# A change to a kernel

A Trainium2 kernel in raw Bass. Each change is traced through the code before it is run; then its result is given, and at the end why.

## The inputs

From the reference program:

~~~python
kernel_name = 'mk_decoder_preln_d2_seqx_r8_b9bcc6'
~~~

The reference program's inputs, by name, type and shape:

~~~text
x: float32 [4, 512, 128]
ctx_1024: float32 [4, 77, 128]
mask_BxS2_bf0: bool [4, 77]
L0_attn_W_qkv: float32 [3, 16, 8, 128]
L0_attn_W_o: float32 [128, 128]
L0_xattn_Wq: float32 [128, 1024]
L0_xattn_Wk: float32 [128, 1024]
L0_xattn_Wv: float32 [128, 1024]
L0_xattn_Wo: float32 [1024, 128]
L0_xattn_ln_g: float32 [128]
L0_xattn_ln_b: float32 [128]
L0_ffn_w_gate: float32 [128, 8]
L0_ffn_w_g: float32 [8, 128, 176]
L0_ffn_w_u: float32 [8, 128, 176]
L0_ffn_w_d: float32 [8, 176, 128]
L1_attn_Wq: float32 [128, 128]
L1_attn_Wkv: float32 [256, 128]
L1_attn_Wproj: float32 [128, 128]
L1_attn_bproj: float32 [128]
L1_xattn_Wk: float32 [128, 128]
L1_xattn_Wv: float32 [128, 128]
L1_xattn_bv: float32 [128]
L1_xattn_Wq: float32 [128, 128]
L1_xattn_bq: float32 [128]
L1_xattn_Wo: float32 [128, 128]
L1_xattn_bo: float32 [128]
L1_ffn_keys: float32 [16, 128]
L1_ffn_w1: float32 [16, 512, 128]
L1_ffn_b1: float32 [16, 512]
L1_ffn_w2: float32 [16, 128, 512]
L1_ffn_b2: float32 [16, 128]
L1_ffn_rw: float32 [16, 128]
L1_ffn_rb: float32 [16]
~~~

## The kernel

This version passes the check below. Parts that the changes do not touch are left out, as marked.

~~~python
from contextlib import ExitStack
import numpy as np
import concourse.bass as bass
from concourse import mybir
F32, BF16, F16 = mybir.dt.float32, mybir.dt.bfloat16, mybir.dt.float16
F32R = mybir.dt.float32r
U8, I32 = mybir.dt.uint8, mybir.dt.int32
BYTES = {F32: 4, F32R: 4, BF16: 2, F16: 2}
ALU = mybir.AluOpType
ACT = mybir.ActivationFunctionType
AX = mybir.AxisListType
P = 128
B, S, D = 4, 512, 128
T = S // P
H = 16
DK = D // H
S2 = 77
DH = 64
VW = 96
E0, M0, K0 = 8, 176, 2
E1, M1, K1 = 16, 512, 4
MT0 = E0 * M0 // P
FT1 = M1 // P
WRING = 3
EPS = 1e-5
CAP = 30.0
NEG = -1e30
GRID = 16.0
MAGIC = 1536.0
QLO, QHI = MAGIC - 128.0, MAGIC + 127.0
VHALF = T * H * (P + DK) // 2
VSTRIDE = H * (P + DK)
UNITS = T * H
SLOTS = 2
ROUNDS = B // SLOTS
STAGES = "ABCDEF"
PIECES = {st: {} for st in STAGES}
def _place(stage, step, *piece):
    PIECES[stage].setdefault(step, []).append(piece)
FIRST = [("A", 0, "T"), ("A", 0, "Q"), ("A", 0, "K"), ("A", 0, "V")]
# ... lines 41 to 49 left out
for _s in range(SLOTS):
    _place("A", 84 + 6 * _s, "E", _s, "kv")
    _place("A", 87 + 6 * _s, "E", _s, "fold")
for _n, _p in enumerate("TQKV"):
    _place("A", 42 + 4 * _n, "A", 1, _p)
_place("A", 100, "B", 0, "T")
_place("B", 10, "B", 1, "T")
_place("B", 27, "C", 0, "T")
_place("B", 28, "C", 0, "gate")
_place("B", 30, "C", 0, "gate2")
_place("B", 33, "C", 0, "gateT")
_place("C", 4, "C", 1, "T")
_place("C", 5, "C", 1, "gate")
_place("C", 6, "C", 1, "gate2")
_place("C", 9, "C", 1, "gateT")
_place("C", 14, "C", 0, "Y")
_place("C", 16, "D", 0, "xq")
_place("C", 17, "D", 0, "T")
_place("C", 18, "D", 0, "Q")
_place("C", 19, "D", 0, "K")
_place("C", 20, "D", 0, "V")
_place("C", 26, "C", 1, "Y")
for _n, _p in enumerate("TQKV"):
    _place("D", 30 + 3 * _n, "D", 1, _p)
_place("D", 26, "D", 1, "xq")
for _i, _p in ((86, "T"), (87, "scores"), (88, "exp"), (89, "probs"), (90, "turn"), (91, "out")):
    _place("D", _i, "E", 0, _p)
for _i, _p in ((104, "T"), (104, "x2"), (105, "gate"), (108, "gate2"), (113, "gateT")):
    _place("D", _i, "F", 0, _p)
for _i, _p in ((3, "T"), (4, "scores"), (5, "exp"), (6, "probs"), (7, "turn"), (8, "out")):
    _place("F", _i, "E", 1, _p)
for _i, _p in ((11, "T"), (11, "x2"), (12, "gate"), (14, "gate2"), (17, "gateT")):
    _place("F", _i, "F", 1, _p)
_place("F", 127, "F", 0, "Y")
_place("F", 135, "F", 1, "Y")
GROUPS = [(0, 0), (1, 0), (2, 0), (0, 1), (1, 1)]
for _e in range(3, E1):
    GROUPS += [(_e, 0), (_e - 1, 1)]
GROUPS.append((E1 - 1, 1))
ADDS = [sum(e > 0 for e, _ in GROUPS[:n]) for n in range(len(GROUPS) + 1)]
SPLIT_0 = (116, 118)
SPLITS = {2: (5, 6), 3: (19, 20)}
SPLITS.update({_e: (8 * _e - 9, 8 * _e - 7) for _e in range(4, E1)})
SPLIT_AT = {i: [(e, k) for e in SPLITS for k in range(2) if SPLITS[e][k] == i] for i in range(8 * E1)}
STEPS = {"A": 2 * UNITS + 10, "B": SLOTS * H + 8, "C": SLOTS * MT0 + 6, "D": 2 * UNITS + 13,
         "E": 0, "F": SLOTS * E1 * FT1 + 9}
ORDER = list(FIRST) + [p for st in STAGES for i in range(STEPS[st]) for p in PIECES[st].get(i, [])
                        if p[2] not in ("gate2", "xq", "x2", "exp", "probs")]
NTH = {p: n for n, p in enumerate(ORDER)}
assert len(NTH) == len(ORDER)
def ln_no(stage, s):
    if stage in "EF":
        return STAGES.index("E") * SLOTS + s * 2 + (stage == "F")
    return STAGES.index(stage) * SLOTS + s
CF, CB, FW, SW = {}, {}, {}, {}
def _columns(table, widths):
    at = 0
    for name, w in widths:
        table[name] = at
        at += w
    return at
CF_COLS = _columns(CF, [("ident", P), ("rope_q", S), ("rope_k", P), ("rope_ks", P), ("kcausal", P),
                        ("headmask", H), ("before", E1 * E1)])
CB_COLS = _columns(CB, [("ident", P), ("causal", P), ("spread0", MT0 * P), ("spread1", E1 * P)])
DSCALE = float(np.float32(DK ** -0.5)) / GRID
def constants():
# ... lines 116 to 133 left out
    put(f, CF, "before", np.tile((e[None, :] < e[:, None]).astype(np.float32).reshape(1, -1), (P, 1)))
# ... lines 135 to 141 left out
FIRST_COLS = _columns(FW, [("wA", 3 * D), ("wAo", D), ("lnB", 2)])
SMALL_COLS = _columns(SW, [("wDraw", 4 * D), ("bpD", D), ("wE", 4 * D), ("bE", 2), ("boE", D), ("keysF", E1),
                           ("rwF", E1), ("rbF", E1), ("b1F", E1 * FT1), ("b2F", E1), ("wCgate", E0)])
def decoder(nc, x, ctx_tok_d, mask_t, const_f, const_b, w_first, w_small, b_wq, b_wk, b_wv, b_wo,
            c_g, c_u, c_d, f_w1, f_w2, out):
    with ExitStack() as stack:
        def sb(name, shape, dt=F32):
            return stack.enter_context(nc.sbuf_tensor(name, shape, dt))
        def sem(name):
            return stack.enter_context(nc.semaphore(name))
        bank = [stack.enter_context(nc.psum_tensor(f"bank{i}", [P, 512], F32)) for i in range(8)]
# ... lines 153 to 159 left out
        before = cf[:, CF["before"]:CF["before"] + E1 * E1].rearrange("p (e j) -> p e j", e=E1)
# ... lines 161 to 200 left out
        X = sb("X", [P, SLOTS, T, D])
# ... lines 202 to 208 left out
        C = sb("C", [P, SLOTS, D])
        Cn = sb("Cn", [P, SLOTS, D])
        CT = sb("CT", [P, SLOTS, P])
# ... lines 212 to 220 left out
        ssum = sb("ssum", [P, 2, H])
# ... lines 222 to 228 left out
        orin = sb("orin", [P, 8])
        Lg = sb("Lg", [P, T, E1])
        cmp1 = sb("cmp1", [P, T, E1, E1], BF16)
        cmp2 = sb("cmp2", [P, T, E1, E1], BF16)
        rank = sb("rank", [P, T, E1])
        gmax = sb("gmax", [P, T])
        gsub = sb("gsub", [P, T, E1])
# ... lines 236 to 240 left out
        GT = sb("GT", [P, SLOTS, S], BF16)
        xsq = sb("xsq", [P, D])
        x2 = sb("x2", [P, T])
# ... lines 244 to 259 left out
            def at(shape, dt):
                n = int(np.prod(shape[1:])) * BYTES[dt] // 4
                view = region[:, used[0]:used[0] + n]
                used[0] += n
                if dt not in (F32, F32R):
                    view = view.bitcast(dt)
                if len(shape) == 3:
                    view = view.rearrange("p (a b) -> p a b", b=shape[2])
                if len(shape) == 4:
                    view = view.rearrange("p (a b c) -> p a b c", b=shape[2], c=shape[3])
                return view
            return at
        ACF, BD, FA, FB, FC = 5632, 8192, 4096, 4096, 2048
        with ExitStack() as over:
            def sb_over(name, shape, dt=F32):
                return over.enter_context(nc.sbuf_tensor(name, shape, dt))
# ... lines 276 to 288 left out
        QT = at([P, SLOTS, S], F32)
        KT = at([P, SLOTS, S], F32)
# ... lines 291 to 301 left out
        acc = at([P, SLOTS, S], F32)
# ... lines 303 to 312 left out
        xq = at([P, S], BF16)
# ... lines 314 to 326 left out
        hh, hl, xTh = at([P, 3, S], F32R), at([P, 3, S], F32R), at([P, SLOTS, S], F32R)
        split_w = [[at([P, M1], F32R) for _ in range(4)] for at in (carver(weights_r0),)]
        at = carver(weights_r12)
        split_w += [[at([P, M1], F32R) for _ in range(4)] for _ in range(2)]
        w1h, w1l, w2h, w2l = zip(*split_w)
        ld_const, ld_x, ld_small = sem("ld_const"), sem("ld_x"), sem("ld_small")
        c_zeroed = sem("c_zeroed")
        ld_B, ld_C = sem("ld_B"), sem("ld_C")
        prep_dve, prep_act, prep_pool, prep_pe = sem("prep_dve"), sem("prep_act"), sem("prep_pool"), sem("prep_pe")
        names = """ld_w1 ld_w2 ld_c ld_next stored0 stored1 vec_step pool_step act_step stats_ready cstats_ready xn_ready
            cn_ready piece_full piece_free k_ready xq_ready dq_ready glog_ready gexp_ready gates_ready
            x2_ready pad_ready x_done v_clean
            a_qm a_vm a_s a_max a_exp a_pT a_ptc a_pv a_rexp a_rT a_rTc a_otn a_out a_xadd
            b_q b_qcs b_s b_tanh b_exp b_causal b_pv b_on b_ot b_otc b_out b_xadd
            c_g c_gub c_silu c_t c_hid c_y c_yc
            d_qm d_qmv d_vm d_s d_y16 d_y16v d_rin d_clip d_exp d_p4 d_pT d_ptc d_pv d_zq d_out d_xadd
            e_kq e_sub e_exp e_p
            f_whi f_wlo f_xl f_hi f_lo f_h f_gelu f_gb f_gbc f_dn f_acc f_sum""".split()
        rs = {n: sem(n) for n in names}
        vdiag = lambda t: t.rearrange("p t (h c) -> p t h c", c=P + DK)[:, :, :, 0:DK]
        def rounded(j):
            return (rs["d_y16v"], j // 3 + 1) if j % 3 == 2 else (rs["d_y16"], j + 1 - (j + 1) // 3)
        with nc.Block() as block:
            @block.sync
            def _(sp):
                sp.dma_start(cf[:], const_f).then_inc(ld_const, 16)
                sp.dma_start(cb[:], const_b).then_inc(ld_const, 16)
                sp.dma_start(first[:], w_first).then_inc(ld_const, 16)
                sp.dma_start(X[:], x[0]).then_inc(ld_x, 16)
                sp.wait_ge(c_zeroed, 1)
                sp.dma_start(C[0:S2], ctx_tok_d[0]).then_inc(ld_x, 16)
                sp.dma_start(small[:], w_small).then_inc(ld_small, 16)
                sp.dma_start(mask_w[:], mask_t).then_inc(ld_small, 16)
                for dst, src in ((wBq[:], b_wq), (wBk[:], b_wk), (wBv[:], b_wv), (wBo[:], b_wo)):
                    sp.dma_start(dst, src).then_inc(ld_B, 16)
                for dst, src in ((wCg[:], c_g), (wCu[:], c_u), (wCd[:], c_d)):
                    sp.dma_start(dst, src).then_inc(ld_C, 16)
                sp.wait_ge(ld_x, 32)
            @block.gpsimd
            def _(pool):
                nc.gpsimd.memset(masked_v[:, 0:VHALF], 0.0)
                nc.gpsimd.memset(Gs0[:], 0.0)
                nc.gpsimd.memset(Gs1[:], 0.0)
                nc.gpsimd.memset(Pe[:], 0.0).then_inc(prep_pool, 1)
            @block.vector
            def _(dve):
                nc.vector.memset(C[:], 0.0).then_inc(c_zeroed, 1)
                nc.vector.memset(masked_v[:, VHALF:2 * VHALF], 0.0)
                nc.vector.memset(Vx[:, :, DH + 1:VW], 0.0)
                nc.vector.memset(Vx[:, :, DH:DH + 1], 1.0)
                nc.vector.memset(ones[:], 1.0)
                nc.vector.memset(neghalf[:], -0.5)
                nc.vector.memset(neg8[:], -8.0)
                nc.vector.memset(padbias[:], NEG).then_inc(prep_dve, 1)
                dve.wait_ge(ld_small, 2 * 16)
                dve.wait_ge(prep_dve, 1)
                nc.vector.tensor_scalar(padbias[0:S2, :], mask_w[:].bitcast(U8), NEG, None, ALU.mult)
                nc.vector.tensor_tensor(keysq[:], keysF[:], keysF[:], ALU.mult)
                nc.vector.scalar_tensor_tensor(wFgate[:], keysF[:], 2.0, rwF[:], ALU.mult, ALU.add)
                nc.vector.tensor_scalar(bqE[:], ones[:], bE[:, 1:2], None, ALU.mult)
                nc.vector.tensor_scalar(wDh[:], wDraw[:], GRID, MAGIC, ALU.mult, ALU.add).then_inc(prep_dve, 1)
                dve.wait_ge(prep_dve, 2)
                nc.vector.tensor_scalar(wDh[:], wDh[:], QLO, QHI, ALU.max, ALU.min).then_inc(prep_dve, 1)
                dve.wait_ge(prep_dve, 3)
                nc.vector.tensor_scalar(wD[:], wDh[:], -MAGIC, None, ALU.add).then_inc(prep_dve, 1)
                dve.wait_ge(prep_pe, 1)
                nc.vector.tensor_tensor(cstF[:], rbF[:], bank[7][:, 0:E1], ALU.subtract).then_inc(prep_dve, 1)
            @block.tensor
            def _(pe):
                pe.wait_ge(prep_dve, 4)
                nc.tensor.matmul(bank[7][:, 0:E1], ones[:], keysq[:], start=True, stop=True).then_inc(prep_pe, 1)
            @block.scalar
            def _(act):
                act.wait_ge(ld_const, 48)
        def bf_bank(n):
            return bank[n][:].bitcast(BF16)
        with nc.Fori(0, ROUNDS) as rnd:
            with nc.Block() as block:
                @block.sync
                def _(sp):
                    for e in range(E1):
                        if e:
                            sp.wait_ge(rs["f_wlo"], 2 * e - 1)
                        sp.dma_start(w1F[:], f_w1[:, e * M1:e * M1 + M1]).then_inc(rs["ld_w1"], 16)
                        if e:
                            sp.wait_ge(rs["f_wlo"], 2 * e)
                        sp.dma_start(w2F[:], f_w2[:, e * M1:e * M1 + M1]).then_inc(rs["ld_w2"], 16)
                    sp.wait_ge(rs["piece_full"], NTH["B", 1, "ctx"] + 1)
                    sp.dma_start(C[0:S2], ctx_tok_d[rnd + 1]).then_inc(rs["ld_c"], 16)
                    for s in range(SLOTS):
                        sp.wait_ge(rs["x_done"], s + 1)
                        sp.dma_start(out[rnd * SLOTS + s], X[:, s]).then_inc(rs[f"stored{s}"], 16)
                    for s in range(SLOTS):
                        sp.wait_ge(rs[f"stored{s}"], 16)
                        sp.dma_start(X[:, s], x[rnd + 1, :, s]).then_inc(rs["ld_next"], 16)
                    sp.wait_ge(rs["ld_c"], 16)
                    sp.wait_ge(rs["ld_next"], 16 * SLOTS)
                @block.tensor
                def _(pe):
                    mm, tr = nc.tensor.matmul, nc.tensor.transpose
                    pe.wait_ge(ld_const, 48)
                    pe.wait_ge(ld_small, 2 * 16)
                    def piece(stage, s, name):
                        if (stage, s, name) not in NTH:
                            return
                        n = NTH[stage, s, name]
                        b7, b7h = bank[7], bf_bank(7)
                        if name == "T":
                            pe.wait_ge(*((rs["xq_ready"], s + 1) if stage == "D" else
                                         (rs["xn_ready"], ln_no(stage, s) + 1)))
                        if name == "ctx":
                            pe.wait_ge(rs["cn_ready"], s + 1)
                        if name in ("V0", "K0"):
                            pe.wait_ge(ld_B, 4 * 16)
# ... lines 441 to 444 left out
                        if name == "gateT":
                            pe.wait_ge(rs["gates_ready"], 2 * (stage == "F") + s + 1)
                        if name == "Y":
                            pe.wait_ge(*((rs["c_yc"], s + 1) if stage == "C" else
                                         (rs["f_sum"], ADDS[-3 + 2 * s])))
                        if stage == "D" and name == "Q":
                            pe.wait_ge(prep_dve, 4)
                        if n:
                            pe.wait_ge(rs["piece_free"], n)
                        if name == "T" and stage == "D":
                            for t in range(T):
# ... lines 456 to 512 left out
                    def pieces(stage, i):
                        for p in PIECES[stage].get(i, []):
                            piece(*p)
# ... lines 516 to 679 left out
                    NF = E1 * SLOTS * FT1
                    for i in range(STEPS["F"]):
# ... lines 682 to 697 left out
                                pe.wait_ge(rs["f_wlo"], 2 * e + 2)
                            pe.wait_ge(rs["f_lo"], j + 1)
                            if f == 0 and g >= 2:
                                pe.wait_ge(rs["f_acc"], g - 1)
                            wh, wl = w2h[e % WRING][:, f * P:f * P + P], w2l[e % WRING][:, f * P:f * P + P]
                            mm(bank[2 + g % 2][:], wh, hh[:, j % 3, :], start=(f == 0), stop=False)
                            mm(bank[2 + g % 2][:], wh, hl[:, j % 3, :], start=False, stop=False)
                            mm(bank[2 + g % 2][:], wl, hh[:, j % 3, :], start=False,
                               stop=(f == FT1 - 1)).then_inc(rs["f_dn"], 1)
                        j = i - 6
                        if 0 <= j < NF and j % FT1 == 0:
                            g = j // FT1
                            e, s = GROUPS[g]
                            if e == 0:
                                pe.wait_ge(rs["piece_free"], NTH["F", s, "gateT"] + 1)
                            if g >= 2:
                                pe.wait_ge(rs["f_gbc"], g - 1)
                            mm(bank[4 + g % 2][:], spread1[:, e * P:e * P + P], GT[:, s, :],
                               start=True, stop=True).then_inc(rs["f_gb"], 1)
                        pieces("F", i)
                @block.scalar
                def _(act):
                    av = nc.scalar.activation
                    def piece(stage, s, name):
# ... lines 722 to 724 left out
                        if name == "gate2":
                            act.wait_ge(rs["glog_ready"], 2 * (stage == "F") + s + 1)
                            E = E0 if stage == "C" else E1
                            av(gexp[:, :, 0:E], gsub[:, :, 0:E], ACT.Exp).then_inc(rs["gexp_ready"], 1)
                        elif name == "x2":
                            act.wait_ge(rs["xn_ready"], ln_no("F", s) + 1)
                            if s:
                                act.wait_ge(free, NTH["F", 0, "gate"] + 1)
                            for t in range(T):
                                if s or t:
                                    act.wait_ge(rs["x2_ready"], s * T + t)
                                av(xsq[:], xn[:, s, t, :], ACT.Square,
                                   accum_out=x2[:, t:t + 1]).then_inc(rs["x2_ready"], 1)
                        elif name == "T":
                            act.wait_ge(full, n + 1)
                            if stage == "B":
                                av(xnT[:, s, :], b7[:], ACT.Identity, bias=lnB[:, 1:2],
                                   scale=lnB[:, 0:1]).then_inc(free, 1)
                            elif stage == "D":
                                av(xqT[:], b7h[:, 0:S], ACT.Copy).then_inc(free, 1)
                            else:
                                if stage == "F":
                                    av(xTh[:, s, :], b7[:], ACT.Copy)
                                av(xnT[:, s, :], b7[:], ACT.Copy).then_inc(free, 1)
                        elif name in "QKV" and stage == "A":
                            act.wait_ge(full, n + 1)
                            if name == "V":
                                if s:
                                    act.wait_ge(rs["a_vm"], s)
                                av(Vtok[:].rearrange("p t d -> p (t d)"), b7[:], ACT.Copy).then_inc(free, 1)
                            else:
                                av((QT if name == "Q" else KT)[:, s, :], b7[:], ACT.Copy).then_inc(free, 1)
                        elif name in "QKV":
                            act.wait_ge(full, n + 1)
                            k = 3 * s + "QKV".index(name)
                            if k:
                                act.wait_ge(rs["dq_ready"], k)
                            av(ph[:], b7[:], ACT.Copy, bias=MAGIC, scale=1.0 / GRID).then_inc(free, 1)
                        elif name == "ctx":
                            act.wait_ge(full, n + 1)
                            av(CnT[:, s, :], b7[:, 0:P], ACT.Identity, bias=lnB[:, 1:2], scale=lnB[:, 0:1])
                            av(CT[:, s, :], b7[:, P:2 * P], ACT.Copy).then_inc(free, 1)
                        elif name in ("V0", "V1"):
                            act.wait_ge(full, n + 1)
# ... lines 769 to 789 left out
                    def pieces(stage, i):
                        for p in PIECES[stage].get(i, []):
                            piece(*p)
# ... lines 793 to 849 left out
                    def split_weight(e, k):
                        act.wait_ge(rs[f"ld_w{k + 1}"], 16 * (e + 1))
                        if e >= WRING:
                            act.wait_ge(rs["f_dn"], (GROUPS.index((e - WRING, 1)) + 1) * FT1)
                        av((w1h, w2h)[k][e % WRING], (w1F, w2F)[k][:], ACT.Copy).then_inc(rs["f_whi"], 1)
# ... lines 855 to 874 left out
                    for i in range(STEPS["F"]):
                        if i < SLOTS * E1 * FT1:
                            e, f = GROUPS[i // FT1][0], i % FT1
                            act.wait_ge(rs["f_h"], i + 1)
                            if i >= 2:
                                act.wait_ge(rs["f_lo"], i - 1)
                            av(hid1[:, i % 2, :], score[i % 3][:], ACT.Gelu, bias=b1F[:, e * FT1 + f:e * FT1 + f + 1]) \
                                .then_inc(rs["f_gelu"], 1)
                        for e, k in SPLIT_AT.get(i, []):
                            split_weight(e, k)
                        j = i - 7
                        if 0 <= j < SLOTS * E1 * FT1 and j % FT1 == 0:
                            q = j // FT1
                            act.wait_ge(rs["f_gb"], q + 1)
                            if q >= 2:
                                act.wait_ge(rs["f_acc"], q - 1)
                            av(GbS[:, q % 2, :], bank[4 + q % 2][:], ACT.Copy).then_inc(rs["f_gbc"], 1)
                        pieces("F", i)
                @block.vector
                def _(dve):
                    v = nc.vector
                    steps = [0]
                    def chain(ins):
                        steps[0] += 1
                        ins.then_inc(rs["vec_step"], 1)
                        dve.wait_ge(rs["vec_step"], steps[0])
                    def stats(s, tiles, signal):
                        for t in tiles:
                            last = v.bn_stats(st6[:, s, t, :], X[:, s, t, :])
                        chain(last)
                        for t in tiles:
                            last = v.bn_aggr(mv[:, s, t, :], st6[:, s, t, :])
                        if signal:
                            last.then_inc(rs["stats_ready"], 1)
                    def piece(stage, s, name):
                        b7 = bank[7]
                        n = NTH.get((stage, s, name))
                        full, free = rs["piece_full"], rs["piece_free"]
                        if stage == "B" and name[0] == "K":
# ... lines 914 to 918 left out
                            v.tensor_tensor(kt1[:], two(b7[:, 0:256]), rope_k, ALU.mult)
                            v.tensor_tensor(kt2[:], two(b7[:, 256:512]), rope_ks, ALU.mult).then_inc(free, 1)
                            dve.wait_ge(free, n + 1)
                            v.tensor_tensor(Kst[:, 2 * k:2 * k + 2, :], kt1[:], kt2[:],
                                            ALU.add).then_inc(rs["k_ready"], 1)
                            dve.wait_ge(rs["k_ready"], s * 8 + k + 1)
                        elif name == "xq":
                            dve.wait_ge(rs["xn_ready"], ln_no("D", s) + 1)
                            if s:
                                dve.wait_ge(full, NTH["D", 0, "T"] + 1)
                            chain(v.tensor_scalar(xh[:], xn[:, s].rearrange("p t d -> p (t d)"), GRID, MAGIC,
                                                  ALU.mult, ALU.add))
                            chain(v.tensor_scalar(xh[:], xh[:], QLO, QHI, ALU.max, ALU.min))
                            v.tensor_scalar(xq[:], xh[:], -MAGIC, None, ALU.add).then_inc(rs["xq_ready"], 1)
                            dve.wait_ge(rs["xq_ready"], s + 1)
                        elif stage == "D" and name in "QKV":
                            dve.wait_ge(free, n + 1)
                            chain(v.tensor_scalar(ph[:], ph[:], QLO, QHI, ALU.max, ALU.min))
                            dst = {"Q": QTd[:, s, :], "K": KTd[:, s, :],
                                   "V": Vq[:, s].rearrange("p t d -> p (t d)")}[name]
                            v.tensor_scalar(dst, ph[:], -MAGIC, None, ALU.add).then_inc(rs["dq_ready"], 1)
                            dve.wait_ge(rs["dq_ready"], 3 * s + "QKV".index(name) + 1)
                        elif name == "fold":
                            dve.wait_ge(rs["e_kq"], s + 1)
                            v.tensor_tensor(vpo[:, s, :], b7[:, P:2 * P], boE[:], ALU.add).then_inc(free, 1)
                        elif name == "scores":
                            sc = b7[:, 0:T * VW].rearrange("p (t c) -> p t c", c=VW)[:, :, 0:S2]
                            dve.wait_ge(full, n + 1)
                            chain(v.tensor_reduce(emax[:], sc, AX.X, ALU.max))
                            v.tensor_tensor(Pe[:, :, 0:S2], sc, emax[:].unsqueeze(2).broadcast_to([P, T, S2]),
                                            ALU.subtract).then_inc(rs["e_sub"], 1)
                            dve.wait_ge(rs["e_sub"], s + 1)
                            v.tensor_copy(orin[:, 0:1], emax[:, 0:1]).then_inc(free, 1)
                        elif name == "probs":
                            pr = Pe[:, :, 0:S2]
# ... lines 954 to 958 left out
                        elif name == "out":
                            dve.wait_ge(full, n + 1)
                            xs = X[:, s].rearrange("p t d -> p (t d)")
                            v.tensor_tensor(xs, xs, b7[:], ALU.add).then_inc(free, 1)
                            dve.wait_ge(free, n + 1)
                            stats(s, range(T), True)
                        elif name == "gate":
                            E = E0 if stage == "C" else E1
                            L = Lg[:, :, 0:E]
                            if stage == "F":
                                dve.wait_ge(rs["piece_free"], NTH["F", s, "T"] + 1)
                                dve.wait_ge(rs["x2_ready"], (s + 1) * T)
                                v.tensor_tensor(xTl[:, s, :], xnT[:, s, :], xTh[:, s, :], ALU.subtract) \
                                    .then_inc(rs["f_xl"], 1)
                            dve.wait_ge(full, n + 1)
                            if stage == "C":
                                v.tensor_copy(L, b7[:, 0:T * E].rearrange("p (t e) -> p t e", e=E)).then_inc(free, 1)
                            else:
                                for t in range(T):
                                    last = v.scalar_tensor_tensor(L[:, t, :], b7[:, t * E:t * E + E], x2[:, t:t + 1],
                                                                  cstF[:], ALU.subtract, ALU.add)
                                last.then_inc(free, 1)
                            dve.wait_ge(free, n + 1)
                            other = L.unsqueeze(2).broadcast_to([P, T, E, E])
                            own = L.unsqueeze(3).broadcast_to([P, T, E, E])
                            c1, c2 = cmp1[:, :, 0:E, 0:E], cmp2[:, :, 0:E, 0:E]
                            v.tensor_tensor(c1, other, own, ALU.is_gt)
                            v.tensor_reduce(gmax[:], L, AX.X, ALU.max)
                            chain(v.tensor_tensor(c2, other, own, ALU.is_equal))
                            v.tensor_tensor(gsub[:, :, 0:E], L, gmax[:].unsqueeze(2).broadcast_to([P, T, E]),
                                            ALU.subtract).then_inc(rs["glog_ready"], 1)
                            chain(v.tensor_tensor(c2, c2, before[:, 0:E, 0:E].unsqueeze(1).broadcast_to([P, T, E, E]),
                                                  ALU.mult))
                            chain(v.tensor_tensor(c1, c1, c2, ALU.add))
                            chain(v.tensor_reduce(rank[:, :, 0:E], c1, AX.X, ALU.add))
                        elif name == "gate2":
                            E, K, G = (E0, K0, Gs0) if stage == "C" else (E1, K1, Gs1)
                            q = 2 * (stage == "F") + s + 1
                            ge, gr = gexp[:, :, 0:E], gres[:, :, 0:E]
                            dve.wait_ge(rs["gexp_ready"], q)
                            chain(v.scalar_tensor_tensor(ge, rank[:, :, 0:E], float(K), ge, ALU.is_lt, ALU.mult))
                            chain(v.tensor_reduce(gsum[:], ge, AX.X, ALU.add))
                            chain(v.reciprocal(gsum[:], gsum[:]))
                            chain(v.tensor_tensor(gr, ge, gsum[:].unsqueeze(2).broadcast_to([P, T, E]), ALU.mult))
                            for k in range(3):
                                part = G[:, :, k * E:k * E + E]
                                ins = v.tensor_copy(part, gr)
                                if k < 2:
                                    chain(ins)
                                    chain(v.tensor_tensor(gr, gr, part, ALU.subtract))
                            ins.then_inc(rs["gates_ready"], 1)
                            dve.wait_ge(rs["gates_ready"], q)
                        elif name == "Y":
                            dve.wait_ge(full, n + 1)
                            xs = X[:, s].rearrange("p t d -> p (t d)")
                            v.tensor_tensor(xs, xs, b7[:], ALU.add).then_inc(free, 1)
                            dve.wait_ge(free, n + 1)
                            if stage == "C":
                                stats(s, range(T), True)
                            else:
                                v.tensor_copy(orin[:, 0:1], ssum[:, 0, 0:1]).then_inc(rs["x_done"], 1)
                    def pieces(stage, i):
                        for p in PIECES[stage].get(i, []):
                            piece(*p)
                    def split_weight(e, k):
                        dve.wait_ge(rs["f_whi"], 2 * e + k + 1)
                        v.tensor_tensor((w1l, w2l)[k][e % WRING], (w1F, w2F)[k][:], (w1h, w2h)[k][e % WRING],
                                        ALU.subtract).then_inc(rs["f_wlo"], 1)
                    v.tensor_copy(padbias_r[:], padbias[:, bass.ds(rnd * SLOTS, SLOTS)]).then_inc(rs["pad_ready"], 1)
                    for s in range(SLOTS):
                        stats(s, range(T), True)
                        chain(v.bn_stats(cst6[:, s, :], C[:, s, :]))
                        v.bn_aggr(cmv[:, s, :], cst6[:, s, :]).then_inc(rs["cstats_ready"], 1)
                    for p in FIRST:
                        piece(*p)
                    for i in range(STEPS["A"]):
                        if i in (0, UNITS + 4):
                            s = i // UNITS
                            dve.wait_ge(rs["piece_free"], NTH["A", s, "V"] + 1)
                            if s:
                                dve.wait_ge(rs["a_pv"], UNITS)
# ... lines 1040 to 1079 left out
                    for i in range(STEPS["B"]):
# ... lines 1081 to 1086 left out
                        if j >= 0 and j % 2 == 1 and j < SLOTS * H:
# ... lines 1088 to 1091 left out
                            O = [bank[3 + k][:, 0:4 * VW].rearrange("p (a c) -> p a c", c=VW) for k in range(2)]
# ... lines 1093 to 1190 left out
                    for i in range(STEPS["F"]):
                        j = i - 1
                        if 0 <= j < SLOTS * E1 * FT1:
                            dve.wait_ge(rs["f_hi"], j + 1)
                            if j >= 3:
                                dve.wait_ge(rs["f_dn"], j - 2)
                            v.tensor_tensor(hl[:, j % 3, :], hid1[:, j % 2, :], hh[:, j % 3, :], ALU.subtract) \
                                .then_inc(rs["f_lo"], 1)
                        for e, k in SPLIT_AT.get(i, []):
                            split_weight(e, k)
                        j = i - 8
                        if 0 <= j < SLOTS * E1 * FT1 and j % FT1 == 0:
                            q = j // FT1
                            e, s = GROUPS[q]
                            dve.wait_ge(rs["f_dn"], (q + 1) * FT1)
                            dve.wait_ge(rs["f_gbc"], q + 1)
                            dst = ytmp[:] if e else acc[:, s, :]
                            if ADDS[q]:
                                dve.wait_ge(rs["f_sum"], ADDS[q])
                            v.scalar_tensor_tensor(dst, bank[2 + q % 2][:], b2F[:, e:e + 1], GbS[:, q % 2, :],
                                                   ALU.add, ALU.mult).then_inc(rs["f_acc"], 1)
                        j = i - 9
                        if 0 <= j < SLOTS * E1 * FT1 and j % FT1 == 0:
                            q = j // FT1
                            e, s = GROUPS[q]
                            if e:
                                dve.wait_ge(rs["f_acc"], q + 1)
                                v.tensor_tensor(acc[:, s, :], acc[:, s, :], ytmp[:], ALU.add).then_inc(rs["f_sum"], 1)
                        pieces("F", i)
                @block.gpsimd
                def _(pool):
                    g = nc.gpsimd
                    steps = [0]
                    def chain(ins):
                        steps[0] += 1
                        ins.then_inc(rs["pool_step"], 1)
                        pool.wait_ge(rs["pool_step"], steps[0])
                    def norm(stage, s, part=None):
                        if part != 0 and part is not None:
                            normalise(s, part - 1)
                            return
                        pool.wait_ge(rs["stats_ready"], ln_no(stage, s) + 1)
                        mean, var = mv[:, s, :, 0], mv[:, s, :, 1]
                        chain(g.tensor_scalar(ve[:, s, :], var, 1.0, EPS, ALU.mult, ALU.add))
                        chain(g.tensor_tensor(rstd[:, s, :], ve[:, s, :], neghalf[:], ALU.pow))
                        if stage == "B":
                            chain(g.tensor_tensor(v2[:, s, :], var, rstd[:, s, :], ALU.mult))
                            chain(g.tensor_tensor(v2[:, s, :], v2[:, s, :], rstd[:, s, :], ALU.mult))
                            chain(g.tensor_scalar(v2[:, s, :], v2[:, s, :], 1.0, EPS, ALU.mult, ALU.add))
                            chain(g.tensor_tensor(v2[:, s, :], v2[:, s, :], neghalf[:], ALU.pow))
                            chain(g.tensor_tensor(rstd[:, s, :], rstd[:, s, :], v2[:, s, :], ALU.mult))
                        chain(g.tensor_tensor(nmr[:, s, :], mean, rstd[:, s, :], ALU.mult))
                        chain(g.tensor_scalar(nmr[:, s, :], nmr[:, s, :], -1.0, 0.0, ALU.mult, ALU.add))
                        if part is None:
                            for t in range(T):
                                normalise(s, t)
                    def normalise(s, t):
                        ins = g.tensor_scalar(xn[:, s, t, :], X[:, s, t, :], rstd[:, s, t:t + 1],
                                              nmr[:, s, t:t + 1], ALU.mult, ALU.add)
                        if t == T - 1:
                            ins.then_inc(rs["xn_ready"], 1)
                    def norm_ctx(s):
                        pool.wait_ge(rs["cstats_ready"], s + 1)
                        c = cve[:, s, :]
                        chain(g.tensor_scalar(c[:, 0:1], cmv[:, s, 1:2], 1.0, EPS, ALU.mult, ALU.add))
                        chain(g.tensor_tensor(c[:, 1:2], c[:, 0:1], neghalf[:, 0:1], ALU.pow))
                        chain(g.tensor_tensor(c[:, 2:3], cmv[:, s, 0:1], c[:, 1:2], ALU.mult))
                        chain(g.tensor_scalar(c[:, 2:3], c[:, 2:3], -1.0, 0.0, ALU.mult, ALU.add))
                        g.tensor_scalar(Cn[:, s, :], C[:, s, :], c[:, 1:2], c[:, 2:3], ALU.mult,
                                        ALU.add).then_inc(rs["cn_ready"], 1)
                    norm("A", 0)
                    for i in range(2 * UNITS):
# ... lines 1263 to 1271 left out
                        if i % UNITS == 0:
                            pool.wait_ge(rs["piece_free"], NTH["A", s, "Q"] + 1)
                        if i >= 4:
                            pool.wait_ge(rs["a_s"], i - 3)
# ... lines 1276 to 1278 left out
                    pool.wait_ge(rs["a_pv"], 2 * UNITS)
                    g.memset(vdiag(Vm), 0.0).then_inc(rs["v_clean"], 1)
                    for j in range(SLOTS * H):
                        if j == H + 7:
# ... lines 1283 to 1289 left out
                    def grid_probs(j):
                        if j < 0:
                            return
                        pool.wait_ge(rs["d_rin"], j + 1)
                        if j >= 3:
                            pool.wait_ge(rs["d_pT"], j - 2)
                        g.tensor_scalar(Pb[:, j % 3, :], Ed[:, j % 3, :], drin[:, j % 4:j % 4 + 1], 8.0,
                                        ALU.mult, ALU.add).then_inc(rs["d_p4"], 1)
                    for i in range(2 * UNITS):
                        if 0 <= i - UNITS - 16 <= T:
                            norm("E", 0, i - UNITS - 16)
                        if 0 <= i - UNITS - 34 <= T:
                            norm("F", 0, i - UNITS - 34)
                        if i % 2 == 0:
                            s, qt, h = i // UNITS, i // H % T, i % H
                            if i % UNITS == 0:
                                pool.wait_ge(rs["dq_ready"], 3 * s + 1)
                            if i >= 4:
                                pool.wait_ge(rs["d_s"], i - 3)
                            g.tensor_scalar(Qmd[:, i % 4, :], QTd[:, s, qt * P:qt * P + P], headmask[:, h:h + 1], 1.0,
                                            ALU.mult, ALU.mult).then_inc(rs["d_qm"], 1)
                        grid_probs(i - 7)
# ... lines 1312 to 1330 left out
def kernel(**inputs):
# ... lines 1332 to 1366 left out
    args = {k: nc.dram_tensor(f"in_{k}", v.shape, mybir.dt.from_np(v.dtype), kind="ExternalInput").ap()
# ... lines 1368 to 1370 left out
    out = nc.dram_tensor("out", (B, S, D), F32, kind="ExternalOutput").ap()
# ... lines 1372 to 1375 left out
~~~

## The check

Each version is built for the chip and then run in the instruction-level simulator with its race detector on. The run must end, and the outputs must be finite and agree with the reference within bounds. A version can fail by a data race, a semaphore race, a deadlock, NaN or inf, wrong values, a read of memory that it has not written, or a refusal by the build. The simulator fills memory that was never written with NaN and refuses most reads of bytes that still belong to an earlier tile. The race detector takes semaphore waits and drains, with what follows from them, as order. Queue order serves between TensorE's matmuls and transposes, except in the row-tile case below; on another engine it does not order a compute instruction's write after an earlier compute instruction's read, whatever the distance. It also counts as data races, when nothing orders them, two engines on one PSUM bank and 32-partition quadrant, reads included; two matmuls from different row tiles of one tiling mode into one bank and quadrant; and two Pool instructions in which different Q7 cores both read or both write the same 16 partitions, the cores being counted from each operand's start partition. A wait on an engine's compute instruction covers its earlier compute instructions. Most reads of SBUF or PSUM bytes last written under another tensor's name are refused, padding included.

## Change 1, to the kernel above

~~~diff
--- before.py
+++ after.py
@@ -56,10 +56,14 @@
 _place("B", 10, "B", 1, "T")
 _place("B", 27, "C", 0, "T")
 _place("B", 28, "C", 0, "gate")
+for _k in range(3):
+    _place("B", 29, "C", 0, f"rank{_k}")
 _place("B", 30, "C", 0, "gate2")
 _place("B", 33, "C", 0, "gateT")
 _place("C", 4, "C", 1, "T")
 _place("C", 5, "C", 1, "gate")
+for _k in range(3):
+    _place("C", 5, "C", 1, f"rank{_k}")
 _place("C", 6, "C", 1, "gate2")
 _place("C", 9, "C", 1, "gateT")
 _place("C", 14, "C", 0, "Y")
@@ -72,13 +76,15 @@
 for _n, _p in enumerate("TQKV"):
     _place("D", 30 + 3 * _n, "D", 1, _p)
 _place("D", 26, "D", 1, "xq")
-for _i, _p in ((86, "T"), (87, "scores"), (88, "exp"), (89, "probs"), (90, "turn"), (91, "out")):
+for _i, _p in ((87, "T"), (88, "scores"), (90, "exp"), (92, "probs"), (95, "turn"), (96, "out")):
     _place("D", _i, "E", 0, _p)
-for _i, _p in ((104, "T"), (104, "x2"), (105, "gate"), (108, "gate2"), (113, "gateT")):
+for _i, _p in ((108, "T"), (108, "x2"), (110, "gate"), (111, "rank0"), (112, "rank1"), (113, "rank2"), (115, "gate2"),
+               (121, "gateT")):
     _place("D", _i, "F", 0, _p)
 for _i, _p in ((3, "T"), (4, "scores"), (5, "exp"), (6, "probs"), (7, "turn"), (8, "out")):
     _place("F", _i, "E", 1, _p)
-for _i, _p in ((11, "T"), (11, "x2"), (12, "gate"), (14, "gate2"), (17, "gateT")):
+for _i, _p in ((11, "T"), (11, "x2"), (12, "gate"), (13, "rank0"), (14, "rank1"), (15, "rank2"), (16, "gate2"),
+               (18, "gateT")):
     _place("F", _i, "F", 1, _p)
 _place("F", 127, "F", 0, "Y")
 _place("F", 135, "F", 1, "Y")
@@ -87,14 +93,14 @@
     GROUPS += [(_e, 0), (_e - 1, 1)]
 GROUPS.append((E1 - 1, 1))
 ADDS = [sum(e > 0 for e, _ in GROUPS[:n]) for n in range(len(GROUPS) + 1)]
-SPLIT_0 = (116, 118)
+SPLIT_0 = (124, 126)
 SPLITS = {2: (5, 6), 3: (19, 20)}
 SPLITS.update({_e: (8 * _e - 9, 8 * _e - 7) for _e in range(4, E1)})
 SPLIT_AT = {i: [(e, k) for e in SPLITS for k in range(2) if SPLITS[e][k] == i] for i in range(8 * E1)}
 STEPS = {"A": 2 * UNITS + 10, "B": SLOTS * H + 8, "C": SLOTS * MT0 + 6, "D": 2 * UNITS + 13,
          "E": 0, "F": SLOTS * E1 * FT1 + 9}
 ORDER = list(FIRST) + [p for st in STAGES for i in range(STEPS[st]) for p in PIECES[st].get(i, [])
-                        if p[2] not in ("gate2", "xq", "x2", "exp", "probs")]
+                        if p[2] not in ("gate2", "xq", "x2", "exp", "probs", "rank0", "rank1", "rank2")]
 NTH = {p: n for n, p in enumerate(ORDER)}
 assert len(NTH) == len(ORDER)
 def ln_no(stage, s):
@@ -333,9 +339,9 @@
         c_zeroed = sem("c_zeroed")
         ld_B, ld_C = sem("ld_B"), sem("ld_C")
         prep_dve, prep_act, prep_pool, prep_pe = sem("prep_dve"), sem("prep_act"), sem("prep_pool"), sem("prep_pe")
-        names = """ld_w1 ld_w2 ld_c ld_next stored0 stored1 vec_step pool_step act_step stats_ready cstats_ready xn_ready
-            cn_ready piece_full piece_free k_ready xq_ready dq_ready glog_ready gexp_ready gates_ready
-            x2_ready pad_ready x_done v_clean
+        names = """ld_w1 ld_w2 ld_c ld_next stored vec_step pool_step act_step stats_ready cstats_ready xn_ready
+            cn_ready piece_full piece_free k_ready xq_ready dq_ready gmax_ready rank_step glog_ready gexp_ready gates_ready
+            x2_ready pad_ready v_clean
             a_qm a_vm a_s a_max a_exp a_pT a_ptc a_pv a_rexp a_rT a_rTc a_otn a_out a_xadd
             b_q b_qcs b_s b_tanh b_exp b_causal b_pv b_on b_ot b_otc b_out b_xadd
             c_g c_gub c_silu c_t c_hid c_y c_yc
@@ -414,13 +420,13 @@
                     sp.wait_ge(rs["piece_full"], NTH["B", 1, "ctx"] + 1)
                     sp.dma_start(C[0:S2], ctx_tok_d[rnd + 1]).then_inc(rs["ld_c"], 16)
                     for s in range(SLOTS):
-                        sp.wait_ge(rs["x_done"], s + 1)
-                        sp.dma_start(out[rnd * SLOTS + s], X[:, s]).then_inc(rs[f"stored{s}"], 16)
-                    for s in range(SLOTS):
-                        sp.wait_ge(rs[f"stored{s}"], 16)
+                        sp.wait_ge(rs["piece_free"], NTH["F", s, "Y"] + 1)
+                        sp.dma_start(out[rnd * SLOTS + s], acc[:, s, :].rearrange("p (t d) -> p t d", d=D)) \
+                            .then_inc(rs["stored"], 16)
                         sp.dma_start(X[:, s], x[rnd + 1, :, s]).then_inc(rs["ld_next"], 16)
                     sp.wait_ge(rs["ld_c"], 16)
                     sp.wait_ge(rs["ld_next"], 16 * SLOTS)
+                    sp.wait_ge(rs["stored"], 16 * SLOTS)
                 @block.tensor
                 def _(pe):
                     mm, tr = nc.tensor.matmul, nc.tensor.transpose
@@ -704,7 +710,7 @@
                             mm(bank[2 + g % 2][:], wh, hl[:, j % 3, :], start=False, stop=False)
                             mm(bank[2 + g % 2][:], wl, hh[:, j % 3, :], start=False,
                                stop=(f == FT1 - 1)).then_inc(rs["f_dn"], 1)
-                        j = i - 6
+                        j = i - 7
                         if 0 <= j < NF and j % FT1 == 0:
                             g = j // FT1
                             e, s = GROUPS[g]
@@ -882,7 +888,7 @@
                                 .then_inc(rs["f_gelu"], 1)
                         for e, k in SPLIT_AT.get(i, []):
                             split_weight(e, k)
-                        j = i - 7
+                        j = i - 8
                         if 0 <= j < SLOTS * E1 * FT1 and j % FT1 == 0:
                             q = j // FT1
                             act.wait_ge(rs["f_gb"], q + 1)
@@ -979,23 +985,34 @@
                                                                   cstF[:], ALU.subtract, ALU.add)
                                 last.then_inc(free, 1)
                             dve.wait_ge(free, n + 1)
+                            v.tensor_reduce(gmax[:], L, AX.X, ALU.max).then_inc(rs["gmax_ready"], 1)
+                        elif name[:4] == "rank":
+                            E, q = (E0 if stage == "C" else E1), 2 * (stage == "F") + s
+                            L = Lg[:, :, 0:E]
                             other = L.unsqueeze(2).broadcast_to([P, T, E, E])
                             own = L.unsqueeze(3).broadcast_to([P, T, E, E])
                             c1, c2 = cmp1[:, :, 0:E, 0:E], cmp2[:, :, 0:E, 0:E]
-                            v.tensor_tensor(c1, other, own, ALU.is_gt)
-                            v.tensor_reduce(gmax[:], L, AX.X, ALU.max)
-                            chain(v.tensor_tensor(c2, other, own, ALU.is_equal))
-                            v.tensor_tensor(gsub[:, :, 0:E], L, gmax[:].unsqueeze(2).broadcast_to([P, T, E]),
-                                            ALU.subtract).then_inc(rs["glog_ready"], 1)
-                            chain(v.tensor_tensor(c2, c2, before[:, 0:E, 0:E].unsqueeze(1).broadcast_to([P, T, E, E]),
-                                                  ALU.mult))
-                            chain(v.tensor_tensor(c1, c1, c2, ALU.add))
-                            chain(v.tensor_reduce(rank[:, :, 0:E], c1, AX.X, ALU.add))
+                            if name == "rank0":
+                                dve.wait_ge(rs["gmax_ready"], q + 1)
+                                v.tensor_tensor(gsub[:, :, 0:E], L, gmax[:].unsqueeze(2).broadcast_to([P, T, E]),
+                                                ALU.subtract).then_inc(rs["glog_ready"], 1)
+                                v.tensor_tensor(c2, other, own, ALU.is_equal).then_inc(rs["rank_step"], 1)
+                            elif name == "rank1":
+                                dve.wait_ge(rs["rank_step"], 4 * q + 1)
+                                v.tensor_tensor(c2, c2, before[:, 0:E, 0:E].unsqueeze(1).broadcast_to([P, T, E, E]),
+                                                ALU.mult)
+                                v.tensor_tensor(c1, other, own, ALU.is_gt).then_inc(rs["rank_step"], 1)
+                            else:
+                                dve.wait_ge(rs["rank_step"], 4 * q + 2)
+                                v.tensor_tensor(c1, c1, c2, ALU.add).then_inc(rs["rank_step"], 1)
+                                dve.wait_ge(rs["rank_step"], 4 * q + 3)
+                                v.tensor_reduce(rank[:, :, 0:E], c1, AX.X, ALU.add).then_inc(rs["rank_step"], 1)
                         elif name == "gate2":
                             E, K, G = (E0, K0, Gs0) if stage == "C" else (E1, K1, Gs1)
                             q = 2 * (stage == "F") + s + 1
                             ge, gr = gexp[:, :, 0:E], gres[:, :, 0:E]
                             dve.wait_ge(rs["gexp_ready"], q)
+                            dve.wait_ge(rs["rank_step"], 4 * q)
                             chain(v.scalar_tensor_tensor(ge, rank[:, :, 0:E], float(K), ge, ALU.is_lt, ALU.mult))
                             chain(v.tensor_reduce(gsum[:], ge, AX.X, ALU.add))
                             chain(v.reciprocal(gsum[:], gsum[:]))
@@ -1011,12 +1028,12 @@
                         elif name == "Y":
                             dve.wait_ge(full, n + 1)
                             xs = X[:, s].rearrange("p t d -> p (t d)")
-                            v.tensor_tensor(xs, xs, b7[:], ALU.add).then_inc(free, 1)
-                            dve.wait_ge(free, n + 1)
                             if stage == "C":
+                                v.tensor_tensor(xs, xs, b7[:], ALU.add).then_inc(free, 1)
+                                dve.wait_ge(free, n + 1)
                                 stats(s, range(T), True)
                             else:
-                                v.tensor_copy(orin[:, 0:1], ssum[:, 0, 0:1]).then_inc(rs["x_done"], 1)
+                                v.tensor_tensor(acc[:, s, :], xs, b7[:], ALU.add).then_inc(free, 1)
                     def pieces(stage, i):
                         for p in PIECES[stage].get(i, []):
                             piece(*p)
@@ -1198,7 +1215,7 @@
                                 .then_inc(rs["f_lo"], 1)
                         for e, k in SPLIT_AT.get(i, []):
                             split_weight(e, k)
-                        j = i - 8
+                        j = i - 9
                         if 0 <= j < SLOTS * E1 * FT1 and j % FT1 == 0:
                             q = j // FT1
                             e, s = GROUPS[q]
@@ -1209,7 +1226,7 @@
                                 dve.wait_ge(rs["f_sum"], ADDS[q])
                             v.scalar_tensor_tensor(dst, bank[2 + q % 2][:], b2F[:, e:e + 1], GbS[:, q % 2, :],
                                                    ALU.add, ALU.mult).then_inc(rs["f_acc"], 1)
-                        j = i - 9
+                        j = i - 10
                         if 0 <= j < SLOTS * E1 * FT1 and j % FT1 == 0:
                             q = j // FT1
                             e, s = GROUPS[q]
@@ -1298,8 +1315,8 @@
                     for i in range(2 * UNITS):
                         if 0 <= i - UNITS - 16 <= T:
                             norm("E", 0, i - UNITS - 16)
-                        if 0 <= i - UNITS - 34 <= T:
-                            norm("F", 0, i - UNITS - 34)
+                        if 0 <= i - UNITS - 38 <= T:
+                            norm("F", 0, i - UNITS - 38)
                         if i % 2 == 0:
                             s, qt, h = i // UNITS, i // H % T, i % H
                             if i % UNITS == 0:
~~~

### Trace

1. Hunks in order.
- Placement: three `rankN` pieces per gate; E0 moves to D 87–96, F0 to D 108–121, the F1 gate tail to F 13–18.
- `SPLIT_0` goes to (124, 126), and `ORDER` excludes the rank names.
- Names: `stored0`, `stored1`, `x_done` out; `stored`, `gmax_ready`, `rank_step` in.
- SP stores from `acc` and reloads X at once.
- PE gate-broadcast offset 6→7 (banks 4/5), ACT `GbS` 7→8.
- DVE: gate split into gate/rank0/rank1/rank2; F `Y` writes `acc`; offsets 8→9 and 9→10.
- Pool `norm("F", 0)` starts 4 steps later.

2. Do the new piece names disturb bank 7's numbering? PE's `piece` returns when the name is not in `NTH`. On ACT the printed tests (`name in "QKV"`, `("V0", "V1")`) do not match "rank0"; ACT lines 769 to 789 are left out. On DVE `name[:4] == "rank"` is reached after the earlier branches fail. `piece_free` still gets one increment per piece, since F `Y` carries one. Numbering holds.

3. Rank counts. q is 0, 1, 2, 3 for C0, C1, F0, F1, the execution order. Increments per gate: is_equal gives 4q+1, is_gt 4q+2, add 4q+3, reduce 4q+4. rank0 for q=0 waits `gmax_ready` 1. rank1 waits 1, rank2 waits 2 then 3, and gate2 uses its own q=1, so `4 * q` is 4. For F1, rank1 waits 13, rank2 14 and 15, gate2 16. All are met by exactly one DVE instruction.

4. Are the operands ordered on DVE? `L` is waited by `free` n+1 before `gmax`. rank1's multiply of `c2` has no increment, but the following is_gt does, and a wait on it covers the multiply. The add then reads finished `c1` and `c2`; the reduce waits 4q+3. The next gate rewrites `Lg` and `gmax`: their last readers, is_gt and the `gsub` subtraction, are covered by the previous gate2's wait of 4(q+1) steps. `gsub` itself is read by ACT's Exp, and DVE waited `gexp_ready` in that gate2. `c1`, `c2` and `rank` are covered likewise. Even in C 5, where all four pieces share one list, the order is gate, rank0, rank1, rank2.

5. F gate timing. F1: DVE issues `glog_ready` 4 in step 13; ACT gate2 at 16 waits 4. ACT step 16 also needs `f_gb` 3 (PE step 15) and `f_acc` 1 (DVE step 9). DVE gate2 at 16 then gets `gexp_ready` 4, having already issued `f_lo` 16. PE `gateT` at 18 waits `gates_ready` 4. Group 3 is (0,1), so PE at 4·3+7=19 waits for `piece_free` of F1 gateT, whose matmuls sit in step 18. The order closes; with the old offset 6 it would have been step 18, ahead of the pieces of that step.

6. Offsets, first and middle trips. For group q: PE broadcast at 4q+7, ACT copy at 4q+8, DVE accumulate at 4q+9, sum at 4q+10. PE needs `f_gbc` g-1 at 4g+7, supplied by ACT step 4g. PE's down matmul of g needs `f_acc` g-1, supplied by DVE step 4g+1. Take g=6: DVE step 25 first does `split_weight(4, 1)`, needing ACT step 25, which needs `f_h` 26, `f_lo` 24 and `f_dn` 20. PE waiting at down tile 24 has finished tile 23 and, if it trails the up matmul by more than one step, up tile 25. The down offset is in left-out lines 682 to 697. Before the change the demand was one step looser; nothing printed makes a cycle.

7. Last trips. `STEPS["F"]` is 128+9=137, so i ends at 136. q=31: PE 131, ACT 132, DVE 133, sum 134. The missing bump of `STEPS` is therefore harmless. `Y` s=0 at 127: `ADDS[-3]`=`ADDS[30]`=28, reached by the sum of q=29, group (15,0), at DVE step 126. `Y` s=1 at 135 needs `ADDS[32]`=30, reached at 134. DVE step 126 needs `f_hi` 126 and `f_dn` 123, that is down tile 122, which PE has passed before its step-127 pieces if its down offset is at most 5. That offset is unseen; an offset of 6 would hang here, but the printed lines do not show it.

8. Does `Y` overwrite `acc` while it is still wanted? PE waits `f_sum`, transposes `acc[:, s, :]` into bank 7 and signals `full`; DVE waits `full` n+1, which covers PE's reads and, through `f_sum`, the earlier DVE sum. After step 127 only groups 30 and 31 run, both s=1, so slot 0 is untouched. The input `xs` was finished by E `out`, waited by `free`. Shapes are all [128, 512] F32, with one PSUM input, which is legal for VectorE.

9. SP. For slot s it waits `piece_free` to `NTH["F", s, "Y"] + 1`, the increment on the acc write itself. The store reads `acc` as [P, T, D], X[:, s]'s old shape. The X reload starts without waiting for the store: does the store read X? No, it reads `acc`. The remaining reader of X is that same DVE add, and Pool's `normalise` precedes through `xn_ready`, PE `T` and the bank chain. Two stores share `stored`, but the only wait is 32, both in full; the Trainium skill's DMA page warns about partial counts, and no partial wait exists. `acc` is reused by the next round only after this wait and the block's end. Old names `x_done`, `stored0/1` have no printed user left. Three names replace three, so the semaphore total is unchanged.

10. Stage D moves. Pool `norm("E", 0)` runs at 80–84, PE `T` at 87. E0 `out` at DVE step 96 gives `stats_ready` 10; Pool waits for 10 at i=64+38=102, holding back `grid_probs(95)`. By then probabilities to 94 and masked queries through 100 are issued, while PE needs only those of steps up to 96; the exact PE offsets are left out, but the lag was 7 steps and is 6 now. Norm F ends at 106, before T at 108 and x2. ACT Exp at 90 and DVE probs at 92 follow `e_sub` from 88. gates: DVE 110–115, ACT gate2 115, PE gateT 121, all below 141.

11. `SPLIT_0` at 124 and 126 is read only in left-out lines. Carved buffers written later than before are no nearer to earlier tenants; w1F's reload waits `f_wlo` and follows. How expert 1's split is placed is unseen, and no guess is made.

12. Weighing: no printed fault was found. The riskiest new access is the overwrite and store of `acc` beside the immediate X reload, closed by `dve.wait_ge(full, n + 1)` and `sp.wait_ge(rs["piece_free"], NTH["F", s, "Y"] + 1)` plus the final `stored` wait. The residual risk is a hang at F step 127 or in the hidden D code. The forecast is a pass.

Verdict before the run: it passes the check (chance of passing: 84 in 100).

### Result

The version passed the check.

## Why change 1 passed

A near version deadlocked:

~~~text
DeadlockException: Deadlock detected!
simulate(): machine quiescent with 7 timeline(s) still parked — deadlock:
  Core 0: ACT waits for PE, PE waits for ACT.
  The program has branches, so an instruction said to be still to come may never run.
  Core 0: ACT is stuck at I-7392 (Activation, kernel.py:795): piece_full (Sem122) is 65 and must be >= 66. PE I-247 (Matmult, kernel.py:465) adds 1 on each pass of its loop, and PE is stuck in that loop at I-4828; 67 more instructions would add to it.
[cut]
~~~

From that version to this one:

~~~diff
--- before.py
+++ after.py
@@ -711,5 +711,5 @@
                             mm(bank[2 + g % 2][:], wl, hh[:, j % 3, :], start=False,
                                stop=(f == FT1 - 1)).then_inc(rs["f_dn"], 1)
-                        j = i - 6
+                        j = i - 7
                         if 0 <= j < NF and j % FT1 == 0:
                             g = j // FT1
@@ -889,5 +889,5 @@
                         for e, k in SPLIT_AT.get(i, []):
                             split_weight(e, k)
-                        j = i - 7
+                        j = i - 8
                         if 0 <= j < SLOTS * E1 * FT1 and j % FT1 == 0:
                             q = j // FT1
@@ -1216,5 +1216,5 @@
                         for e, k in SPLIT_AT.get(i, []):
                             split_weight(e, k)
-                        j = i - 8
+                        j = i - 9
                         if 0 <= j < SLOTS * E1 * FT1 and j % FT1 == 0:
                             q = j // FT1
@@ -1227,5 +1227,5 @@
                             v.scalar_tensor_tensor(dst, bank[2 + q % 2][:], b2F[:, e:e + 1], GbS[:, q % 2, :],
                                                    ALU.add, ALU.mult).then_inc(rs["f_acc"], 1)
-                        j = i - 9
+                        j = i - 10
                         if 0 <= j < SLOTS * E1 * FT1 and j % FT1 == 0:
                             q = j // FT1
~~~

The tightest place is PE's gate broadcast for group 3, `(0, 1)`, the first slot-1 group with `e == 0`. Before it PE runs `pe.wait_ge(rs["piece_free"], NTH["F", s, "gateT"] + 1)`. PE itself issues that piece from `pieces("F", i)`, at the end of a step. Change 1 moves F1 `gateT` from 17 to 18.

With `j = i - 6`, group 3 falls at step 12 + 6 = 18. The wait then stands ahead of the `gateT` piece in the same step, so PE waits for a release that can only follow its own later instruction. With `j = i - 7` it falls at 19, after the piece.

The near version's message fits. ACT lacks one `piece_full` increment (65, needs 66), and PE is stuck inside its loop. The pair is ACT's F1 `gateT` wait and this PE wait. The message does not name the piece, and ACT's `gateT` lines are left out, but the count identifies it: I-247 and 67 more instructions make 68 pieces that add to `piece_full`, and the last three in `ORDER` are F1 `gateT` and the two F `Y` pieces, so the 66th is F1 `gateT`. The earlier kernel had offset 6 but `gateT` at 17, so its step 18 was late enough.

The ACT and DVE offsets move by one too, which puts copy, accumulate and sum at 4q+8, 4q+9 and 4q+10. The deciding rule comes from the code: PE takes its waits in program order, so a wait must not precede the instruction that leads to its increment.

The trace in hindsight. The forecast was right. Step 5 decided it: it puts group 3 at step 19 and notes that offset 6 gives step 18, "ahead of the pieces of that step". The near run bears this out. Step 12 ranked the `acc` store above this tighter place, though step 5 had closed it.

Step 8's "transposes `acc[:, s, :]` into bank 7", step 6's and step 7's PE down offset, step 10's stage D lags and step 11's `SPLIT_0` rest on left-out lines. The pass settles that none of these places deadlocks or races in the simulator, including the doubt at F step 127. On the chip these are not run.

To carry over. When a piece is moved to a later step of a software-pipelined loop, recompute the step of every wait on that piece's release. On the engine that issues the piece, the wait must come after it in program order, also within one step.
